# A change to a kernel

A Trainium2 kernel in raw Bass. Each change is traced through the code before it is run; then its result is given, and at the end why.

## The inputs

From the reference program:

~~~python
kernel_name = 'mk_vit_tower_d1_tok_img768_r4_7be031'
~~~

The reference program's inputs, by name, type and shape:

~~~text
x: float32 [8, 3, 128, 128]
L0_tok_W: float32 [192, 768]
L0_tok_b: float32 [192]
L0_attn_wq: float32 [192, 192]
L0_attn_bq: float32 [192]
L0_attn_wk: float32 [192, 192]
L0_attn_bk: float32 [192]
L0_attn_wv: float32 [192, 192]
L0_attn_bv: float32 [192]
L0_attn_wo: float32 [192, 192]
L0_attn_bo: float32 [192]
L0_ffn_phi: float32 [192, 32, 32]
L0_ffn_scale: float32 [1]
L0_ffn_w1: float32 [32, 192, 768]
L0_ffn_b1: float32 [32, 768]
L0_ffn_w2: float32 [32, 768, 192]
L0_ffn_b2: float32 [32, 192]
~~~

## The kernel

This version passes the check below. Parts that the changes do not touch are left out, as marked.

~~~python
import concourse.bass as bass
from concourse import mybir
from contextlib import ExitStack
F32 = mybir.dt.float32
F32R = mybir.dt.float32r
ALU = mybir.AluOpType
ACT = mybir.ActivationFunctionType
AX = mybir.AxisListType
P = 128
B, L, D = 8, 64, 192
DC = D - P
NT = B * L // P
PK = 6
E, S, H = 32, 32, 768
HT = H // P
ROWS = S * B
EG = 4
NG = E // EG
GC = EG * S
# ... lines 20 to 25 stand in the diff
    ctx = ExitStack()
    with ctx:
        def sb(name, shape, dt=F32):
            return ctx.enter_context(nc.sbuf_tensor(name, shape, dt))
        def sem(name):
            return ctx.enter_context(nc.semaphore(name))
        rawA = sb("rawA", [P, EG, H + HT * D + HT])
        rawC = sb("rawC", [DC, EG, H])
        w1h = sb("w1h", [P, 2, H], F32R)
        w1l = sb("w1l", [P, 2, H], F32R)
        w1c = sb("w1c", [P, 2, H], F32R)
        w2s = sb("w2s", [P, 2, HT, 2 * D], F32R)
        xABh = sb("xABh", [P, EG, ROWS], F32R)
# ... lines 39 to 46 left out
        eog = sb("eog", [P, B, D])
        cws = sb("cws", [P, NT, GC])
        cwT = sb("cwT", [P, NT * P])
        dwn = sb("dwn", [P, NT, GC])
        pe_exp = sb("pe_exp", [P, NT, E * S])
        gate = sb("gate", [P, NT, E])
        gexp = sb("gexp", [P, NT, E])
        gateT = sb("gateT", [E, NT * P])
        xnp = sb("xnp", [P, B, D + DC])
        ident = sb("ident", [P, P])
        ones = sb("ones", [P, P])
        mhalf = sb("mhalf", [P, E * S // P])
        h = sb("h", [P, NT, D])
# ... lines 60 to 66 stand in the diff
        bqk_c = sb("bqk_c", [DC, 2])
        phA = sb("phA", [P, E * S])
        phC = sb("phC", [DC, E * S])
        scl = sb("scl", [P, 1])
        b2s = sb("b2s", [E, D])
        st = sb("st", [P, NT, 6])
        mv = sb("mv", [P, NT, 2])
        ve = sb("ve", [P, NT])
        rstd = sb("rstd", [P, NT])
        rve = sb("rve", [P, NT])
        pw = sb("pw", [P, NT, 2])
        pwr = sb("pwr", [P, NT, 2])
        f2n = sb("f2n", [P, NT])
        pss = sb("pss", [P, E * S // P])
        pinv = sb("pinv", [P, E * S // P])
# ... lines 82 to 84 left out
        mE = sb("mE", [P, NT, E])
        nM = sb("nM", [P, NT])
        tE = sb("tE", [P, NT, E])
        sE = sb("sE", [P, NT, E])
        rE = sb("rE", [P, NT, E])
        uE = sb("uE", [P, NT, E])
        uS = sb("uS", [P, NT])
        ru = sb("ru", [P, NT])
        xTs = pe_exp[:, 0:3, :].rearrange("p a n -> p (a n)").rearrange("p (k t) -> p k t", k=PK)
        phsq = pe_exp[:, 3, :]
        wtk = eog[:, 0:PK, :]
        qA, kA = hf[:, 0:512], hf[:, 512:1024]
        qC, kC = hf[0:DC, 1024:1536], hf[0:DC, 1536:2048]
        yA, yC = hf[:, 2048:2560], hf[0:DC, 2560:3072]
        phsqC = hf[0:DC, 2048:3072]
        dsc = phsq.rearrange("p (c n) -> p c n", n=P)
        phAh, phAl = (hh[:, a, 0:4, :].rearrange("p t r -> p (t r)") for a in range(2))
        phCs = hl[:, 0, 0:4, :].rearrange("p t r -> p (t r)")
        uABh, uABl, uCh, uCl = (x[:, 0:2, :].rearrange("p a r -> p (a r)") for x in (xABh, xABl, xCh, xCl))
        prob = cws
        probT = cwT
        R = ctx.enter_context(nc.psum_tensor("R", [P, 4, 512], F32))
        EO = ctx.enter_context(nc.psum_tensor("EO", [P, 2, 512], F32))
        Y = ctx.enter_context(nc.psum_tensor("Y", [P, 2, 512], F32))
        G = 3
        tok_in, bias_in, attn_in, phi_in, b2_in = (sem(n) for n in ("tok_in", "bias_in", "attn_in", "phi_in", "b2_in"))
        w1_in = [sem(f"w1_in{s}") for s in range(EG)]
        w2_in = [sem(f"w2_in{s}") for s in range(EG)]
        eo_in = [sem(f"eo_in{s}") for s in range(EG)]
        out_done = sem("out_done")
        const_up, id_up = sem("const_up"), sem("id_up")
        tok_mm, ve_up, rstd_up, xn1_up = (sem(n) for n in ("tok_mm", "ve_up", "rstd_up", "xn1_up"))
# ... lines 117 to 123 stand in the diff
        lg_mm, lgm_up, lge_up, nM_up, tE_up, rE_up, gate_up, gT_mm, gT_up = (
            sem(n) for n in ("lg_mm", "lgm_up", "lge_up", "nM_up", "tE_up", "rE_up", "gate_up", "gT_mm", "gT_up"))
        link_s = sem("dve_link")
        w1_hi, w1_lo, w2_hi, w2_lo = (sem(n) for n in ("w1_hi", "w1_lo", "w2_hi", "w2_lo"))
        f1_bank, gelu_bank, h_hi, h_hi1, h_lo = (sem(n) for n in ("f1_bank", "gelu_bank", "h_hi", "h_hi1", "h_lo"))
        f2_bank, eo_cp, eo_add = (sem(n) for n in ("f2_bank", "eo_cp", "eo_add"))
        cws_up, cwT_mm, cwT_up, comb = (sem(n) for n in ("cws_up", "cwT_mm", "cwT_up", "comb"))
        dwn_up = sem("dwn_up")
        sl_mm, sl_hi, sl_lo = (sem(n) for n in ("sl_mm", "sl_hi", "sl_lo"))
        block = ctx.enter_context(nc.Block())
        def wait(eng, s, value):
            if not isinstance(value, int) or value > 0:
                eng.wait_ge(s, value)
        def groups(eng, body):
            body(0, True, False)
            with eng.Fori(1, NG - 1) as j:
                body(j, False, False)
            body(NG - 1, False, True)
        def load(slot, e):
            nc.sync.dma_start(rawA[:, slot, 0:H], wA[bass.ds(e, 1), :, 0:H]).then_inc(w1_in[slot], 16)
            nc.sync.dma_start(rawC[:, slot, :], wC[bass.ds(e, 1), :, :]).then_inc(w1_in[slot], 16)
            nc.sync.dma_start(rawA[:, slot, H:], wA[bass.ds(e, 1), :, H:]).then_inc(w2_in[slot], 16)
        def hidden(par, k):
            at = (par * HT + 2 * k) * ROWS
            return hf[:, at:at + 2 * ROWS].rearrange("p (t r) -> p t r", t=2)
        def slot_bank(q):
            return R[:, (G, 0, 1, 2)[q], :].rearrange("p (b n) -> p n b", b=4)
# ... lines 151 to 162 stand in the diff
            sp.dma_start(phC[:, :], phi[P:D, :]).then_inc(phi_in, 16)
# ... lines 164 to 170 stand in the diff
            sp.dma_start(bqk[:, :], bqkAB).then_inc(attn_in, 16)
            sp.dma_start(bqk_c[:, :], bqkC).then_inc(attn_in, 16)
            for e in range(EG):
                load(e, e)
            sp.dma_start(b2s[:, :], b2).then_inc(b2_in, 16)
            def body(j, first, last):
                for i in range(EG):
                    e = j * EG + i
                    for r in range(2):
                        sp.wait_ge(eo_add, e * 2 + (r + 1))
                        if i == 0 and r == 0:
                            wait(sp, comb, j)
                        at = S * i + SB * r
                        sp.dma_start(eog[at:at + SB, :, :], eot[:, r, :]).then_inc(eo_in[i], 16)
                    if not last:
                        sp.wait_ge(w1_lo, e + 1)
                        sp.wait_ge(w2_lo, e + 1)
                        sp.wait_ge(gelu_bank, e * 3 + 3)
                        load(i, e + EG)
            groups(sp, body)
            for t in range(2):
                sp.wait_ge(fin_up, t + 1)
                sp.dma_start(out_v[:, 2 * t:2 * t + 2, :], xn[:, 2 * t:2 * t + 2, :]).then_inc(out_done, 16)
            sp.wait_ge(out_done, 32)
        @block.gpsimd
        def _(pool):
            nc.gpsimd.memset(ident[:, :], 0.0).then_inc(id_up, 1)
            nc.gpsimd.memset(ones[:, :], 1.0).then_inc(const_up, 1)
            nc.gpsimd.memset(mhalf[:, :], -0.5).then_inc(const_up, 1)
            pool.wait_ge(id_up, 1)
            nc.gpsimd.affine_select(out=ident[:, :], in_=ident[:, :], compare_op=ALU.not_equal, fill=1.0, base=0,
                                    pattern=[[-1, P]], channel_multiplier=1).then_inc(id_up, 1)
            nc.gpsimd.memset(prob[:, :, :], 0.0).then_inc(const_up, 1)
            nc.gpsimd.memset(xnp[:, :, :], 0.0).then_inc(const_up, 1)
            pool.wait_ge(const_up, 4)
            pool.wait_ge(phss_up, 1)
            nc.gpsimd.tensor_tensor(pinv[:, :], pss[:, :], mhalf[:, :], ALU.pow).then_inc(pinv_up, 1)
# ... lines 208 to 228 stand in the diff
                return nc.gpsimd.tensor_tensor(
# ... lines 230 to 238 stand in the diff
                    if i == 0:
                        wait(pool, cwT_mm, j)
                        for t in range(NT):
                            x = weights(cws, j, t, gexp)
                        x.then_inc(cws_up, 1)
                    if i == 1 and not last:
                        pool.wait_ge(sl_mm, j * 4 + 4)
                        for t in range(NT):
                            weights(dwn, j + 1, t, rE).then_inc(dwn_up, 1)
            groups(pool, body)
        @block.scalar
        def _(act):
# ... lines 251 to 253 left out
            def w1_split(e, par, slot, grp):
                act.wait_ge(w1_in[slot], grp * 32 + 32)
                wait(act, f1_bank, (e - 2) * 3 + 3 if not isinstance(e, int) or e >= 2 else 0)
                nc.scalar.activation(w1h[:, par, :], rawA[:, slot, 0:H], ACT.Copy).then_inc(w1_hi, 1)
                nc.scalar.activation(w1c[0:DC, par, :], rawC[:, slot, :], ACT.Copy).then_inc(w1_hi, 1)
            def w2_split(e, par, slot, grp):
                act.wait_ge(w2_in[slot], grp * 16 + 16)
                wait(act, f2_bank, (e - 2) * 2 + 2 if not isinstance(e, int) or e >= 2 else 0)
                nc.scalar.activation(w2s[:, par, :, 0:D],
                                     rawA[:, slot, H:H + HT * D].rearrange("p (t d) -> p t d", t=HT),
                                     ACT.Copy).then_inc(w2_hi, 1)
            def gelu(n, par, slot, grp):
                act.wait_ge(w2_in[slot], grp * 16 + 16)
                wait(act, h_lo, (n - 2) * 3 + 3 if not isinstance(n, int) or n >= 2 else 0)
                for k in range(3):
                    act.wait_ge(f1_bank, n * 3 + (k + 1))
                    for m in range(2):
                        t = 2 * k + m
                        at = par * HT * ROWS + t * ROWS
                        g = nc.scalar.activation(hf[:, at:at + ROWS], R[:, k, m * ROWS:(m + 1) * ROWS], ACT.Gelu,
                                                 bias=rawA[:, slot, H + HT * D + t:H + HT * D + t + 1])
                    g.then_inc(gelu_bank, 1)
                act.wait_ge(gelu_bank, n * 3 + 2)
                wait(act, f2_bank, (n - 2) * 2 + 2 if not isinstance(n, int) or n >= 2 else 0)
                nc.scalar.activation(hh[:, par, 2:4, :], hidden(par, 1), ACT.Copy).then_inc(h_hi1, 1)
            def slots_hi(jj):
                for q in range(4):
# ... lines 281 to 290 stand in the diff
                    act.wait_ge(attn_in, 64)
                    act.wait_ge(phss_mm, 1)
                act.wait_ge(qk_mm, t + 1)
                nc.scalar.activation(qA[:, c], R[:, t, 0:P], ACT.Identity, bias=bqk[:, 0:1])
                nc.scalar.activation(qC[:, c], R[0:DC, t, P:2 * P], ACT.Identity, bias=bqk_c[:, 0:1])
                nc.scalar.activation(kA[:, c], R[:, t, 2 * P:3 * P], ACT.Identity, bias=bqk[:, 1:2])
                nc.scalar.activation(kC[:, c], R[0:DC, t, 3 * P:4 * P], ACT.Identity,
                                     bias=bqk_c[:, 1:2]).then_inc(qk_up, 1)
            def exps(t):
                act.wait_ge(nmx_up, t + 1)
                act.wait_ge(const_up, 4)
                for a in range(2):
                    r = slice(L * a, L * a + L)
                    x = nc.scalar.activation(prob[r, t, L * a:L * a + L], R[r, t, L * a:L * a + L], ACT.Exp,
                                             bias=nmx[r, t:t + 1], accum_out=asum[r, t:t + 1])
                x.then_inc(exp_up, 1)
            def pT(t):
                act.wait_ge(pT_mm, t + 1)
                nc.scalar.activation(probT[:, P * t:P * t + P], R[:, t, P:2 * P], ACT.Copy).then_inc(pT_up, 1)
            def yT(t):
                c = slice(P * t, P * t + P)
                act.wait_ge(y_mm, t + 1)
                nc.scalar.activation(yA[:, c], R[:, t, 2 * P:3 * P], ACT.Copy)
# ... lines 314 to 322 stand in the diff
            def logits(t):
                act.wait_ge(lgm_up, t + 1)
# ... lines 325 to 335 stand in the diff
            nc.scalar.activation(gateT[:, :], EO[0:E, 0, :], ACT.Copy).then_inc(gT_up, 1)
            gelu(0, 0, 0, 0)
            def body(j, first, last):
                for i in range(EG):
                    e = j * EG + i
                    more = not (last and i == EG - 1)
                    if not (last and i >= EG - 2):
                        w1_split(e + 2, i % 2, (i + 2) % EG, j + (i + 2) // EG)
                    if more:
                        gelu(e + 1, (i + 1) % 2, (i + 1) % EG, j + (i + 1) // EG)
                    if more:
                        w2_split(e + 1, (i + 1) % 2, (i + 1) % EG, j + (i + 1) // EG)
                    for r in range(2):
                        act.wait_ge(f2_bank, e * 2 + (r + 1))
                        wait(act, eo_add, e * 2 + (r - 1))
                        nc.scalar.activation(eol[:, r, :], EO[:, r, D:2 * D], ACT.Copy).then_inc(eo_cp, 1)
                        if r == 0:
                            if i == 1:
                                act.wait_ge(cwT_mm, j + 1)
                                wait(act, comb, j)
                                nc.scalar.activation(cwT[:, :], R[:, G, :], ACT.Copy).then_inc(cwT_up, 1)
# ... lines 357 to 360 left out
        def _(dve):
            links = [0]
            def link(ins):
                links[0] += 1
                ins.then_inc(link_s, 1)
                dve.wait_ge(link_s, links[0])
            def w1_split(e, par, slot, grp):
                dve.wait_ge(w1_hi, e * 2 + 1)
                nc.vector.tensor_tensor(w1l[:, par, :], rawA[:, slot, 0:H], w1h[:, par, :].bitcast(F32), ALU.subtract)
                dve.wait_ge(w1_hi, e * 2 + 2)
                nc.vector.tensor_tensor(w1c[DC:P, par, :], rawC[:, slot, :], w1c[0:DC, par, :].bitcast(F32),
                                        ALU.subtract).then_inc(w1_lo, 1)
            def w2_split(e, par, slot, grp):
                dve.wait_ge(w2_hi, e + 1)
                nc.vector.tensor_tensor(w2s[:, par, :, D:2 * D],
                                        rawA[:, slot, H:H + HT * D].rearrange("p (t d) -> p t d", t=HT),
                                        w2s[:, par, :, 0:D].bitcast(F32), ALU.subtract).then_inc(w2_lo, 1)
            def h_split(n, par):
                wait(dve, f2_bank, (n - 2) * 2 + 2 if not isinstance(n, int) or n >= 2 else 0)
# ... lines 380 to 382 left out
                def lo(k):
                    nc.vector.tensor_tensor(hl[:, par, 2 * k:2 * k + 2, :], hidden(par, k),
                                            hh[:, par, 2 * k:2 * k + 2, :].bitcast(F32), ALU.subtract).then_inc(h_lo, 1)
                hi(0)
                dve.wait_ge(h_hi, n * 2 + 1)
                lo(0)
                hi(2)
                dve.wait_ge(h_hi1, n + 1)
                lo(1)
                dve.wait_ge(h_hi, n * 2 + 2)
                lo(2)
            def slots_lo(jj):
                for q in range(4):
                    hi, lo = ((xABh, xABl), (xCh, xCl))[q % 2]
# ... lines 397 to 405 stand in the diff
            def norm1(t):
# ... lines 407 to 418 stand in the diff
                    r = slice(L * a, L * a + L)
                    x = nc.vector.tensor_reduce(nmx[r, t:t + 1], R[r, t, L * a:L * a + L], AX.X, ALU.max, negate=True)
                x.then_inc(nmx_up, 1)
            def probs(t):
                dve.wait_ge(exp_up, t + 1)
                link(nc.vector.reciprocal(arec[:, t:t + 1], asum[:, t:t + 1]))
                nc.vector.tensor_scalar(prob[:, t, :], prob[:, t, :], arec[:, t:t + 1], None,
# ... lines 426 to 433 stand in the diff
                link(nc.vector.reciprocal(rve[:, t:t + 1], pw[:, t, 0:1]))
                nc.vector.tensor_scalar(pw[:, t, 1:2], mv[:, t, 1:2], rve[:, t:t + 1], L2_EPS2 / D, ALU.mult,
                                        ALU.max).then_inc(pw_up, 1)
            def norm2(t):
                dve.wait_ge(pwr_up, t + 1)
                link(nc.vector.tensor_scalar(f2n[:, t:t + 1], pwr[:, t, 0:1], pwr[:, t, 1:2], float(D) ** -0.5,
                                             ALU.mult, ALU.mult))
                nc.vector.tensor_scalar(xn[:, t, :], h[:, t, :], mv[:, t, 0:1], f2n[:, t:t + 1], ALU.subtract,
                                        ALU.mult).then_inc(xn2_up, 1)
            def bc(x):
                return x.unsqueeze(2).broadcast_to([P, E, S])
            def less_max(t):
                lg = logit_banks(t).rearrange("p a (e s) -> p (a e) s", s=S)
                dve.wait_ge(lg_mm, t + 1)
                link(nc.vector.tensor_reduce(mE[:, t, :], lg, AX.X, ALU.max))
                nc.vector.tensor_tensor(pe_exp[:, t, :].rearrange("p (e s) -> p e s", s=S), lg, bc(mE[:, t, :]),
                                        ALU.subtract).then_inc(lgm_up, 1)
                nc.vector.tensor_reduce(nM[:, t:t + 1], mE[:, t, :], AX.X, ALU.max, negate=True).then_inc(nM_up, 1)
            def sums(t):
                dve.wait_ge(lge_up, t + 1)
# ... lines 454 to 471 stand in the diff
                                        ALU.subtract).then_inc(phl_up, 1)
# ... lines 473 to 499 stand in the diff
            link(nc.vector.tensor_reduce(uS[:, :], uE[:, :, :], AX.X, ALU.add))
            link(nc.vector.reciprocal(ru[:, :], uS[:, :]))
# ... lines 502 to 507 stand in the diff
                for i in range(EG):
                    e = j * EG + i
                    more = not (last and i == EG - 1)
                    if not (last and i >= EG - 2):
                        w1_split(e + 2, i % 2, (i + 2) % EG, j + (i + 2) // EG)
                    if more:
                        h_split(e + 1, (i + 1) % 2)
                    if more and i != 2:
                        w2_split(e + 1, (i + 1) % 2, (i + 1) % EG, j + (i + 1) // EG)
                    for r in range(2):
                        dve.wait_ge(eo_cp, e * 2 + (r + 1))
                        if not (first and i == 0):
                            dve.wait_ge(eo_in[(i - 1) % EG], (j + 1 if i else j) * EO_IN)
                        nc.vector.tensor_tensor(eot[:, r, :], EO[:, r, 0:D], eol[:, r, :], ALU.add).then_inc(eo_add, 1)
                        if r == 0 and i == 2:
                            if not last:
                                slots_lo(j + 1)
                            w2_split(e + 1, (i + 1) % 2, (i + 1) % EG, j + (i + 1) // EG)
            groups(dve, body)
            dve.wait_ge(comb, NG)
            for t in range(2):
                nc.vector.tensor_tensor(xn[:, 2 * t:2 * t + 2, :],
                                        Y[:, t, 0:2 * D].rearrange("p (a d) -> p a d", a=2),
                                        h[:, 2 * t:2 * t + 2, :], ALU.add).then_inc(fin_up, 1)
        @block.tensor
        def _(pe):
            mm = nc.tensor.matmul
            pe.wait_ge(phsq_up, 1)
            pe.wait_ge(const_up, 4)
            for c in range(E * S // P):
# ... lines 538 to 561 stand in the diff
                pe.wait_ge(attn_in, 64)
                for w in range(2):
                    at = 2 * P * w
                    mm(R[:, t, at:at + P], wat[:, w, 0:P], xT2[:, 0, c], start=True, stop=False)
                    mm(R[:, t, at:at + P], watC[:, w, 0:P], xT2[0:DC, 1, c], start=False, stop=True)
                    mm(R[0:DC, t, at + P:at + 2 * P], wat[:, w, P:D], xT2[:, 0, c], start=True, stop=False)
                    x = mm(R[0:DC, t, at + P:at + 2 * P], watC[:, w, P:D], xT2[0:DC, 1, c], start=False, stop=True)
# ... lines 569 to 576 stand in the diff
                mm(R[:, t, 0:P], qA[:, c], kA[:, c], start=True, stop=False)
                mm(R[:, t, 0:P], qC[:, c], kC[:, c], start=False, stop=True).then_inc(sc_mm, 1)
            def pT(t):
                pe.wait_ge(prob_up, t + 1)
                nc.tensor.transpose(R[:, t, P:2 * P], prob[:, t, :], ident[:, :]).then_inc(pT_mm, 1)
            def yT(t):
                c = slice(P * t, P * t + P)
                pe.wait_ge(pT_up, t + 1)
                pe.wait_ge(v_up, t + 1)
                mm(R[:, t, 2 * P:3 * P], v[:, t, 0:P], probT[:, c], start=True, stop=True)
                mm(R[0:DC, t, 3 * P:4 * P], v[:, t, P:D], probT[:, c], start=True, stop=True).then_inc(y_mm, 1)
# ... lines 588 to 600 stand in the diff
                pe.wait_ge(xnT_up, t + 1)
                wait(pe, lgm_up, t - 1)
                for a in range(2):
                    bank = logit_banks(t)[:, a, :]
                    n = slice(512 * a, 512 * a + 512)
                    mm(bank, uABh[:, c], phAh[:, n], start=True, stop=False)
                    mm(bank, uABh[:, c], phAl[:, n], start=False, stop=False)
                    mm(bank, uABl[:, c], phAh[:, n], start=False, stop=False)
                    mm(bank, uCh[:, c], phCs[:, n], start=False, stop=False)
# ... lines 610 to 619 stand in the diff
                    part = (slice(0, P), slice(P, 2 * P))[q % 2]
                    if q == 0:
                        wait(pe, cwT_up, jj)
                    else:
                        wait(pe, gelu_bank, jj * 12 + (q - 3))
                    for b in range(4):
                        bi = 4 * (q // 2) + b
                        x = mm(R[:, (G, 0, 1, 2)[q], GC * b:GC * b + GC], xnp[:, bi, part],
                               dwn[:, bi // 2, :], start=True, stop=True)
                    x.then_inc(sl_mm, 1)
            def f1(n, par, slot):
                pe.wait_ge(w1_lo, n + 1)
                for k in range(3):
                    wait(pe, gelu_bank, (n - 1) * 3 + (k + 1) if not isinstance(n, int) or n >= 1 else 0)
                    for m in range(2):
                        t = 2 * k + m
                        c = slice(P * t, P * t + P)
                        o = R[:, k, m * ROWS:(m + 1) * ROWS]
                        mm(o, w1h[:, par, c], xABh[:, slot, :], start=True, stop=False)
                        mm(o, w1h[:, par, c], xABl[:, slot, :], start=False, stop=False)
                        mm(o, w1l[:, par, c], xABh[:, slot, :], start=False, stop=False)
                        mm(o, w1c[:, par, c], xCh[:, slot, :], start=False, stop=False)
                        x = mm(o, w1c[:, par, c], xCl[:, slot, :], start=False, stop=True)
                    x.then_inc(f1_bank, 1)
            def f2(e, par, r):
# ... lines 645 to 647 left out
                wait(pe, eo_add, e * 2 + (r - 1))
                for t in range(HT):
                    rows = slice(P * r, P * r + P)
                    mm(EO[:, r, 0:2 * D], hh[:, par, t, rows], w2s[:, par, t, :], start=(t == 0), stop=False)
                    x = mm(EO[:, r, 0:D], hl[:, par, t, rows], w2s[:, par, t, 0:D], start=False, stop=(t == HT - 1))
                x.then_inc(f2_bank, 1)
            def combine(j, last):
# ... lines 655 to 657 left out
                for b in range(B):
                    half, at = L * (b % 2), D * ((b // 2) % 2)
                    x = mm(Y[half:half + L, b // 4, at:at + D], cwT[:, L * b:L * b + L], eog[:, b, :],
                           start=False, stop=last, skip_group_check=True)
                x.then_inc(comb, 1)
            pe.wait_ge(xnp_up, B)
            pe.wait_ge(lgm_up, NT)
            slots(0)
            pe.wait_ge(gate_up, 1)
            for t in range(NT):
                nc.tensor.transpose(EO[0:E, 0, P * t:P * t + P], gate[:, t, :], ident[:, :]).then_inc(gT_mm, 1)
# ... lines 669 to 672 left out
            for t in range(NT):
                mm(Y[:, t // 2, D * (t % 2):D * (t % 2) + D], gateT[:, P * t:P * t + P], b2s[:, :],
                   start=(t % 2 == 0), stop=False, skip_group_check=True)
            def body(j, first, last):
                for i in range(EG):
# ... lines 678 to 685 left out
                    if i == 1:
                        pe.wait_ge(cws_up, j + 1)
                        pe.wait_ge(sl_lo, j * 4 + 4)
                        for t in range(NT):
                            x = nc.tensor.transpose(R[:, G, P * t:P * t + P], cws[:, t, :], ident[:, :])
# ... lines 691 to 696 left out
_INS = ["xT", "wtokT", "rowbias", "wattnAB", "wattnC", "bqkAB", "bqkC", "phi", "scale", "b2", "wA", "wC"]
def kernel(**inputs):
    import numpy as np
    import concourse.bacc as bacc
    from concourse.bass_utils import run_bass_kernel_spmd
    def t(name):
        return np.asarray(inputs[name])
    x = t("x").reshape(B, 3, L, 2, P).transpose(4, 1, 3, 0, 2).reshape(P, PK, B * L)
    wtok = t("L0_tok_W").T.reshape(PK, P, D).transpose(1, 0, 2)
    attn = np.stack([t(f"L0_attn_w{c}").T for c in "qkvo"], axis=1)
    bqk = np.stack([t("L0_attn_bq"), t("L0_attn_bk")], axis=1)
    w1, b1, w2 = t("L0_ffn_w1"), t("L0_ffn_b1"), t("L0_ffn_w2")
    w2p = w2.reshape(E, HT, P, D).transpose(0, 2, 1, 3).reshape(E, P, HT * D)
    b1p = b1.reshape(E, HT, P).transpose(0, 2, 1)
# ... lines 711 to 717 stand in the diff
        "bqkC": bqk[P:],
        "phi": t("L0_ffn_phi").reshape(D, E * S),
        "scale": t("L0_ffn_scale"),
        "b2": t("L0_ffn_b2"),
        "wA": np.concatenate([w1[:, :P, :], w2p, b1p], axis=2),
        "wC": w1[:, P:, :],
    }
    arrays = {k: np.ascontiguousarray(a) for k, a in arrays.items()}
    nc = bacc.Bacc("TRN2", target_bir_lowering=False, num_devices=1)
    args = [nc.dram_tensor(f"{k}_dram", arrays[k].shape, mybir.dt.from_np(arrays[k].dtype), kind="ExternalInput").ap()
            for k in _INS]
    args.append(nc.dram_tensor("out_dram", (B, L, D), F32, kind="ExternalOutput").ap())
# ... lines 730 to 732 left out
~~~

## The check

Each version is built for the chip and then run in the instruction-level simulator with its race detector on. The run must end, and the outputs must be finite and agree with the reference within bounds. A version can fail by a data race, a semaphore race, a deadlock, NaN or inf, wrong values, a read of memory that it has not written, or a refusal by the build. The simulator fills memory that was never written with NaN and refuses most reads of bytes that still belong to an earlier tile.

## Change 1, to the kernel above

~~~diff
--- before.py
+++ after.py
@@ -20,6 +20,7 @@
 EO_IN = 2 * 16
 LN_EPS = 1e-5
 L2_EPS2 = 1e-24
+TILE_US = 8.0
 SB = S // 2
 def vit_block(nc, xT, wtokT, rowbias, wattnAB, wattnC, bqkAB, bqkC, phi, scale, b2, wA, wC, out):
     out_v = out.rearrange("b l d -> (b l) d").rearrange("(t p) d -> p t d", p=P)
@@ -60,7 +61,7 @@
         xn = sb("xn", [P, NT, D])
         xT2 = sb("xT2", [P, 2, NT * P])
         v = sb("v", [P, NT, D])
-        rb = sb("rb", [P, 3, D])
+        rb = sb("rb", [1, 3, D])
         wat = sb("wat", [P, 4, D])
         watC = sb("watC", [DC, 4, D])
         bqk = sb("bqk", [P, 2])
@@ -117,7 +118,7 @@
         t1_mm, x1T_up, qk_mm, v_mm, qk_up, v_up = (sem(n) for n in ("t1_mm", "x1T_up", "qk_mm", "v_mm", "qk_up", "v_up"))
         sc_mm, nmx_up, exp_up, prob_up, pT_mm, pT_up = (sem(n) for n in ("sc_mm", "nmx_up", "exp_up", "prob_up", "pT_mm", "pT_up"))
         y_mm, y_up, o_mm, h2_up, pw_up, pwr_up = (sem(n) for n in ("y_mm", "y_up", "o_mm", "h2_up", "pw_up", "pwr_up"))
-        hb_up, xn2_up, t2_mm, xnT_up, xnp_up, fin_up = (sem(n) for n in ("hb_up", "xn2_up", "t2_mm", "xnT_up", "xnp_up", "fin_up"))
+        h_up, xn2_up, t2_mm, xnT_up, xnp_up, fin_up = (sem(n) for n in ("h_up", "xn2_up", "t2_mm", "xnT_up", "xnp_up", "fin_up"))
         phsq_up, phss_mm, phss_up, pinv_up, dsc_up, dsc_mm, phin_up = (
             sem(n) for n in ("phsq_up", "phss_mm", "phss_up", "pinv_up", "dsc_up", "dsc_mm", "phin_up"))
         phh_up, phl_up, xnh_up = (sem(n) for n in ("phh_up", "phl_up", "xnh_up"))
@@ -151,12 +152,12 @@
         def images(x, half):
             return x[:, :, :].rearrange("p e (s b) -> p (e s) b", b=B)[:, :, 4 * half:4 * half + 4]
         def logit_banks(t):
-            return Y[:, :, :] if t % 2 == 0 else R[:, t - 1:t + 1, :]
+            return Y[:, :, :] if t % 2 == 0 else EO[:, :, :]
         def wave(*stages):
-            for step in range(NT + max(lag for _, lag in stages)):
-                for stage, lag in stages:
-                    if 0 <= step - lag < NT:
-                        stage(step - lag)
+            turns = [(lag + t * TILE_US, stage, t) for stage, lag, tiles in stages for t in tiles]
+            for _, stage, t in sorted(turns, key=lambda turn: turn[0]):
+                stage(t)
+        all_tiles, once = range(NT), range(1)
         @block.sync
         def _(sp):
             sp.dma_start(phA[:, :], phi[0:P, :]).then_inc(phi_in, 16)
@@ -164,7 +165,7 @@
             sp.dma_start(wtk, wtokT).then_inc(tok_in, 16)
             for a in range(2):
                 sp.dma_start(xTs[:, 3 * a:3 * a + 3, :], xT[:, 3 * a:3 * a + 3, :]).then_inc(tok_in, 16)
-            sp.dma_start(rb[:, :, :], rowbias.partition_broadcast(P)).then_inc(bias_in, 16)
+            sp.dma_start(rb[:, :, :], rowbias).then_inc(bias_in, 16)
             sp.dma_start(scl[:, :], scale.partition_broadcast(P)).then_inc(bias_in, 16)
             sp.dma_start(wat[:, :, :], wattnAB).then_inc(attn_in, 16)
             sp.dma_start(watC[:, :, :], wattnC).then_inc(attn_in, 16)
@@ -208,21 +209,18 @@
             def pow1(t):
                 pool.wait_ge(ve_up, t + 1)
                 nc.gpsimd.tensor_tensor(rstd[:, t:t + 1], ve[:, t:t + 1], mhalf[:, 0:1], ALU.pow).then_inc(rstd_up, 1)
+                pool.wait_ge(rstd_up, t + 1)
             def pow2(t):
                 pool.wait_ge(pw_up, t + 1)
                 nc.gpsimd.tensor_tensor(pwr[:, t, :], pw[:, t, :], mhalf[:, 0:2], ALU.pow).then_inc(pwr_up, 1)
+                pool.wait_ge(pwr_up, t + 1)
             def spread(t):
                 pool.wait_ge(xn2_up, t + 1)
                 for a in range(2):
                     r = slice(L * a, L * a + L)
-                    if a:
-                        pool.wait_ge(xnp_up, 2 * t + a)
-                    else:
-                        pool.wait_ge(pwr_up, min(t + 2, NT))
                     nc.gpsimd.tensor_copy(xnp[r, 2 * t + a, 0:D], xn[r, t, :])
                     nc.gpsimd.tensor_copy(xnp[r, 2 * t + a, D:], xn[r, t, P:D]).then_inc(xnp_up, 1)
-                pool.wait_ge(xnp_up, 2 * t + 2)
-            wave((pow1, 0), (pow2, 3), (spread, 4))
+                    pool.wait_ge(xnp_up, 2 * t + a + 1)
             def experts_of(x, j, t):
                 return x[:, t, bass.ds(j * EG, EG)].unsqueeze(2).broadcast_to([P, EG, S])
             def weights(dst, j, t, scales):
@@ -230,9 +228,12 @@
                     dst[:, t, :].rearrange("p (e s) -> p e s", s=S),
                     pe_exp[:, t, bass.ds(j * GC, GC)].rearrange("p (e s) -> p e s", s=S),
                     experts_of(scales, j, t), ALU.mult)
-            for t in range(NT):
+            def first_dwn(t):
                 pool.wait_ge(rE_up, t + 1)
                 weights(dwn, 0, t, rE).then_inc(dwn_up, 1)
+                pool.wait_ge(dwn_up, t + 1)
+            wave((pow1, 1.1, all_tiles), (pow2, 13.3, all_tiles), (spread, 14.8, all_tiles),
+                 (first_dwn, 24.6, all_tiles))
             pool.wait_ge(gate_up, 1)
             def body(j, first, last):
                 for i in range(2):
@@ -281,10 +282,17 @@
                     x = (xABh, xCh)[q % 2]
                     act.wait_ge(sl_mm, jj * 4 + (q + 1))
                     nc.scalar.activation(images(x, q // 2), slot_bank(q), ACT.Copy).then_inc(sl_hi, 1)
+            def tokens(t):
+                act.wait_ge(tok_mm, t + 1)
+                nc.scalar.activation(h[:, t, :], R[:, t, 0:D], ACT.Copy).then_inc(h_up, 1)
+            def values(t):
+                act.wait_ge(v_mm, t + 1)
+                nc.scalar.activation(v[:, t, :], EO[:, t % 2, 2 * P:2 * P + D], ACT.Copy).then_inc(v_up, 1)
             def x1T(t):
                 act.wait_ge(t1_mm, t + 1)
-                nc.scalar.activation(xT2[:, 0, P * t:P * t + P], EO[:, 0, 0:P], ACT.Copy)
-                nc.scalar.activation(xT2[0:DC, 1, P * t:P * t + P], EO[0:DC, 0, P:2 * P], ACT.Copy).then_inc(x1T_up, 1)
+                nc.scalar.activation(xT2[:, 0, P * t:P * t + P], EO[:, t % 2, 0:P], ACT.Copy)
+                nc.scalar.activation(xT2[0:DC, 1, P * t:P * t + P], EO[0:DC, t % 2, P:2 * P],
+                                     ACT.Copy).then_inc(x1T_up, 1)
             def qk(t):
                 c = slice(P * t, P * t + P)
                 if t == 0:
@@ -314,9 +322,9 @@
                 nc.scalar.activation(yC[:, c], R[0:DC, t, 3 * P:4 * P], ACT.Copy).then_inc(y_up, 1)
             def xnT(t):
                 act.wait_ge(t2_mm, t + 1)
-                nc.scalar.activation(uABh[:, P * t:P * t + P], EO[:, 1, 0:P], ACT.Copy)
-                nc.scalar.activation(uCh[:, P * t:P * t + P], EO[:, 1, P:2 * P], ACT.Copy).then_inc(xnh_up, 1)
-            def phi_hi():
+                nc.scalar.activation(uABh[:, P * t:P * t + P], R[:, t, 2 * P:3 * P], ACT.Copy)
+                nc.scalar.activation(uCh[:, P * t:P * t + P], R[:, t, 3 * P:4 * P], ACT.Copy).then_inc(xnh_up, 1)
+            def phi_hi(_):
                 act.wait_ge(phin_up, 1)
                 nc.scalar.activation(phAh, phA[:, :], ACT.Copy)
                 nc.scalar.activation(phCs[0:DC, :], phC[:, :], ACT.Copy).then_inc(phh_up, 1)
@@ -325,11 +333,11 @@
                 nc.scalar.activation(pe_exp[:, t, :], pe_exp[:, t, :], ACT.Exp).then_inc(lge_up, 1)
                 act.wait_ge(nM_up, t + 1)
                 nc.scalar.activation(tE[:, t, :], mE[:, t, :], ACT.Exp, bias=nM[:, t:t + 1]).then_inc(tE_up, 1)
-            def first_weights(t):
-                (lambda: w1_split(0, 0, 0, 0), lambda: w2_split(0, 0, 0, 0), lambda: w1_split(1, 1, 1, 0),
-                 lambda: None)[t]()
-            wave((x1T, 0), (exps, 1), (lambda t: phi_hi() if t == 1 else None, 0), (qk, 0), (pT, 1), (yT, 1),
-                 (xnT, 2), (logits, 2), (first_weights, 1))
+            wave((tokens, 0.2, all_tiles), (x1T, 2.9, all_tiles), (qk, 5.3, all_tiles), (values, 6.3, all_tiles),
+                 (exps, 7.6, all_tiles), (phi_hi, 8.6, once), (pT, 9.4, all_tiles), (yT, 10.4, all_tiles),
+                 (xnT, 15.7, all_tiles), (logits, 21.8, all_tiles),
+                 (lambda _: w1_split(0, 0, 0, 0), 13.0, once), (lambda _: w1_split(1, 1, 1, 0), 18.7, once),
+                 (lambda _: w2_split(0, 0, 0, 0), 27.0, once))
             nc.scalar.preload_act_table(ACT.Gelu)
             slots_hi(0)
             act.wait_ge(gT_mm, NT)
@@ -397,9 +405,8 @@
                     dve.wait_ge(sl_hi, jj * 4 + (q + 1))
                     nc.vector.tensor_tensor(images(lo, q // 2), slot_bank(q), images(hi, q // 2).bitcast(F32),
                                             ALU.subtract).then_inc(sl_lo, 1)
-            def tokens(t):
-                dve.wait_ge(tok_mm, t + 1)
-                link(nc.vector.tensor_tensor(h[:, t, :], R[:, t, 0:D], rb[:, 0, :], ALU.add))
+            def stats1(t):
+                dve.wait_ge(h_up, t + 1)
                 link(nc.vector.bn_stats(st[:, t, :], h[:, t, :]))
                 link(nc.vector.bn_aggr(mv[:, t, :], st[:, t, :]))
                 nc.vector.tensor_scalar(ve[:, t:t + 1], mv[:, t, 1:2], LN_EPS, None, ALU.add).then_inc(ve_up, 1)
@@ -407,12 +414,6 @@
                 dve.wait_ge(rstd_up, t + 1)
                 nc.vector.tensor_scalar(xn[:, t, :], h[:, t, :], mv[:, t, 0:1], rstd[:, t:t + 1], ALU.subtract,
                                         ALU.mult).then_inc(xn1_up, 1)
-            def hbias(t):
-                dve.wait_ge(xn1_up, t + 1)
-                nc.vector.tensor_tensor(h[:, t, :], h[:, t, :], rb[:, 2, :], ALU.add).then_inc(hb_up, 1)
-            def vbias(t):
-                dve.wait_ge(v_mm, t + 1)
-                nc.vector.tensor_tensor(v[:, t, :], EO[:, 0, 2 * P:2 * P + D], rb[:, 1, :], ALU.add).then_inc(v_up, 1)
             def score_max(t):
                 dve.wait_ge(sc_mm, t + 1)
                 for a in range(2):
@@ -426,8 +427,7 @@
                                         ALU.mult).then_inc(prob_up, 1)
             def residual(t):
                 dve.wait_ge(o_mm, t + 1)
-                dve.wait_ge(hb_up, t + 1)
-                link(nc.vector.tensor_tensor(h[:, t, :], EO[:, 1, 2 * P:2 * P + D], h[:, t, :], ALU.add))
+                link(nc.vector.tensor_tensor(h[:, t, :], R[:, t, 0:D], h[:, t, :], ALU.add))
                 link(nc.vector.bn_stats(st[:, t, :], h[:, t, :]))
                 link(nc.vector.bn_aggr(mv[:, t, :], st[:, t, :]))
                 link(nc.vector.tensor_scalar(pw[:, t, 0:1], mv[:, t, 1:2], LN_EPS, None, ALU.add))
@@ -454,18 +454,18 @@
                 link(nc.vector.tensor_reduce(sE[:, t, :], pe_exp[:, t, :].rearrange("p (e s) -> p e s", s=S), AX.X,
                                              ALU.add))
                 nc.vector.reciprocal(rE[:, t, :], sE[:, t, :]).then_inc(rE_up, 1)
-            def phi_diagonals():
+            def phi_diagonals(_):
                 dve.wait_ge(pinv_up, 1)
                 dve.wait_ge(id_up, 2)
                 for c in range(E * S // P):
                     nc.vector.tensor_scalar(dsc[:, c, :], ident[:, :], pinv[:, c:c + 1], scl[:, 0:1], ALU.mult,
                                             ALU.mult).then_inc(dsc_up, 1)
-            def phi_scale():
+            def phi_scale(_):
                 dve.wait_ge(dsc_mm, E * S // P)
                 flat = Y[:, :, :].rearrange("p a n -> p (a n)")
                 nc.vector.tensor_tensor(phA[:, :], flat, phA[:, :], ALU.mult)
                 nc.vector.tensor_tensor(phC[:, :], flat[0:DC, :], phC[:, :], ALU.mult).then_inc(phin_up, 1)
-            def phi_lo():
+            def phi_lo(_):
                 dve.wait_ge(phh_up, 1)
                 nc.vector.tensor_tensor(phAl, phA[:, :], phAh.bitcast(F32), ALU.subtract)
                 nc.vector.tensor_tensor(phCs[DC:P, :], phC[:, :], phCs[0:DC, :].bitcast(F32),
@@ -473,27 +473,17 @@
             def xnT_lo(t):
                 c = slice(P * t, P * t + P)
                 dve.wait_ge(xnh_up, t + 1)
-                nc.vector.tensor_tensor(uABl[:, c], EO[:, 1, 0:P], uABh[:, c].bitcast(F32), ALU.subtract)
-                nc.vector.tensor_tensor(uCl[:, c], EO[:, 1, P:2 * P], uCh[:, c].bitcast(F32),
+                nc.vector.tensor_tensor(uABl[:, c], R[:, t, 2 * P:3 * P], uABh[:, c].bitcast(F32), ALU.subtract)
+                nc.vector.tensor_tensor(uCl[:, c], R[:, t, 3 * P:4 * P], uCh[:, c].bitcast(F32),
                                         ALU.subtract).then_inc(xnT_up, 1)
-            def first_weights(t):
-                (lambda: None, lambda: w1_split(0, 0, 0, 0), lambda: w2_split(0, 0, 0, 0),
-                 lambda: w1_split(1, 1, 1, 0))[t]()
             dve.wait_ge(phss_mm, 1)
             nc.vector.tensor_scalar(pss[:, :], Y[:, 0, 0:E * S // P], L2_EPS2, None, ALU.max).then_inc(phss_up, 1)
             dve.wait_ge(bias_in, 32)
-            tokens(0)
-            tokens(1)
-            norm1(0)
-            wave((lambda t: phi_diagonals() if t == 0 else None, 0),
-                 (score_max, 1), (probs, 1),
-                 (lambda t: tokens(t + 2) if t + 2 < NT else None, 0),
-                 (lambda t: norm1(t + 1) if t + 1 < NT else None, 0),
-                 (hbias, 0),
-                 (vbias, 0),
-                 (lambda t: phi_scale() if t == 0 else None, 0),
-                 (xnT_lo, 2), (residual, 1), (lambda t: phi_lo() if t == 0 else None, 1), (norm2, 1),
-                 (less_max, 2), (sums, 2), (first_weights, 1))
+            wave((stats1, 0.5, all_tiles), (norm1, 1.8, all_tiles), (phi_diagonals, 2.5, once), (phi_scale, 5.0, once),
+                 (score_max, 7.1, all_tiles), (probs, 8.4, all_tiles), (phi_lo, 10.5, once),
+                 (residual, 11.8, all_tiles), (norm2, 14.1, all_tiles), (xnT_lo, 16.2, all_tiles),
+                 (less_max, 19.2, all_tiles), (sums, 23.0, all_tiles),
+                 (lambda _: w1_split(0, 0, 0, 0), 14.8, once), (lambda _: w1_split(1, 1, 1, 0), 18.8, once))
             dve.wait_ge(tE_up, NT)
             dve.wait_ge(rE_up, NT)
             link(nc.vector.tensor_tensor(uE[:, :, :], sE[:, :, :], tE[:, :, :], ALU.mult))
@@ -502,6 +492,7 @@
             rub = ru[:, :].unsqueeze(2).broadcast_to([P, NT, E])
             nc.vector.tensor_tensor(gate[:, :, :], uE[:, :, :], rub, ALU.mult)
             nc.vector.tensor_tensor(gexp[:, :, :], tE[:, :, :], rub, ALU.mult).then_inc(gate_up, 1)
+            w2_split(0, 0, 0, 0)
             slots_lo(0)
             h_split(0, 0)
             def body(j, first, last):
@@ -538,24 +529,27 @@
                 mm(Y[:, 0, c:c + 1], phsq[:, P * c:P * c + P], ones[:, 0:1], start=True, stop=False)
                 x = mm(Y[:, 0, c:c + 1], phsqC[:, P * c:P * c + P], ones[0:DC, 0:1], start=False, stop=True)
             x.then_inc(phss_mm, 1)
+            def bias(bank, k):
+                return mm(bank, ones[0:1, :], rb[0:1, k, :], start=False, stop=True)
             def tok(t):
                 for k in range(PK):
-                    x = mm(R[:, t, 0:D], xTs[:, k, P * t:P * t + P], wtk[:, k, :], start=(k == 0), stop=(k == PK - 1))
-                x.then_inc(tok_mm, 1)
+                    mm(R[:, t, 0:D], xTs[:, k, P * t:P * t + P], wtk[:, k, :], start=(k == 0), stop=False)
+                if t == 0:
+                    pe.wait_ge(bias_in, 32)
+                bias(R[:, t, 0:D], 0).then_inc(tok_mm, 1)
             def transposes(bank, src, t, done):
                 nc.tensor.transpose(bank[:, 0:P], src[:, t, 0:P], ident[:, :])
                 nc.tensor.transpose(bank[0:DC, P:2 * P], src[:, t, P:D], ident[:, :]).then_inc(done, 1)
-            def norm_rows(t):
-                if t == 0:
-                    pe.wait_ge(phss_up, 1)
-                    for c8 in range(E * S // P):
-                        pe.wait_ge(dsc_up, c8 + 1)
-                        mm(Y[:, c8 // 4, P * (c8 % 4):P * (c8 % 4) + P], ones[:, :], dsc[:, c8, :],
-                           start=True, stop=True).then_inc(dsc_mm, 1)
+            def norm_rows(_):
+                pe.wait_ge(phss_up, 1)
+                for c in range(E * S // P):
+                    pe.wait_ge(dsc_up, c + 1)
+                    mm(Y[:, c // 4, P * (c % 4):P * (c % 4) + P], ones[:, :], dsc[:, c, :],
+                       start=True, stop=True).then_inc(dsc_mm, 1)
             def t1(t):
                 pe.wait_ge(xn1_up, t + 1)
-                wait(pe, v_up, t)
-                transposes(EO[:, 0, :], xn, t, t1_mm)
+                wait(pe, v_up, t - 1)
+                transposes(EO[:, t % 2, 0:2 * P], xn, t, t1_mm)
             def qk(t):
                 c = slice(P * t, P * t + P)
                 pe.wait_ge(x1T_up, t + 1)
@@ -569,8 +563,10 @@
                 x.then_inc(qk_mm, 1)
             def vv(t):
                 c = slice(P * t, P * t + P)
-                mm(EO[:, 0, 2 * P:2 * P + D], xT2[:, 0, c], wat[:, 2, :], start=True, stop=False)
-                mm(EO[:, 0, 2 * P:2 * P + D], xT2[0:DC, 1, c], watC[:, 2, :], start=False, stop=True).then_inc(v_mm, 1)
+                bank = EO[:, t % 2, 2 * P:2 * P + D]
+                mm(bank, xT2[:, 0, c], wat[:, 2, :], start=True, stop=False)
+                mm(bank, xT2[0:DC, 1, c], watC[:, 2, :], start=False, stop=False)
+                bias(bank, 1).then_inc(v_mm, 1)
             def scores(t):
                 c = slice(P * t, P * t + P)
                 pe.wait_ge(qk_up, t + 1)
@@ -588,13 +584,14 @@
             def proj(t):
                 c = slice(P * t, P * t + P)
                 pe.wait_ge(y_up, t + 1)
-                wait(pe, xnT_up, t)
-                mm(EO[:, 1, 2 * P:2 * P + D], yA[:, c], wat[:, 3, :], start=True, stop=False)
-                mm(EO[:, 1, 2 * P:2 * P + D], yC[:, c], watC[:, 3, :], start=False, stop=True).then_inc(o_mm, 1)
+                bank = R[:, t, 0:D]
+                mm(bank, yA[:, c], wat[:, 3, :], start=True, stop=False)
+                mm(bank, yC[:, c], watC[:, 3, :], start=False, stop=False)
+                bias(bank, 2).then_inc(o_mm, 1)
             def t2(t):
                 pe.wait_ge(xn2_up, t + 1)
-                mm(EO[DC:P, 1, P:2 * P], xn[:, t, P:D], ident[:, :], start=True, stop=True)
-                transposes(EO[:, 1, :], xn, t, t2_mm)
+                mm(R[DC:P, t, 3 * P:4 * P], xn[:, t, P:D], ident[:, :], start=True, stop=True)
+                transposes(R[:, t, 2 * P:4 * P], xn, t, t2_mm)
             def logits(t):
                 c = slice(P * t, P * t + P)
                 pe.wait_ge(phl_up, 1)
@@ -610,10 +607,9 @@
                     x = mm(bank, uCl[:, c], phCs[:, n], start=False, stop=True)
                 x.then_inc(lg_mm, 1)
             pe.wait_ge(tok_in, 48)
-            tok(0)
-            tok(1)
-            wave((t1, 0), (scores, 1), (lambda t: tok(t + 2) if t + 2 < NT else None, 0), (norm_rows, 0),
-                 (qk, 0), (pT, 1), (vv, 0), (t2, 2), (yT, 1), (proj, 1), (logits, 2))
+            wave((tok, -3.0, all_tiles), (t1, 2.3, all_tiles), (norm_rows, 3.0, once), (qk, 3.4, all_tiles),
+                 (vv, 5.1, all_tiles), (scores, 6.5, all_tiles), (pT, 9.0, all_tiles), (yT, 9.8, all_tiles),
+                 (proj, 10.9, all_tiles), (t2, 14.9, all_tiles), (logits, 16.8, all_tiles))
             def slots(jj):
                 pe.wait_ge(dwn_up, jj * NT + NT)
                 for q in range(4):
@@ -711,7 +707,7 @@
     arrays = {
         "xT": x,
         "wtokT": wtok,
-        "rowbias": np.stack([t("L0_tok_b"), t("L0_attn_bv"), t("L0_attn_bo")]),
+        "rowbias": np.stack([t("L0_tok_b"), t("L0_attn_bv"), t("L0_attn_bo")])[None],
         "wattnAB": attn[:P],
         "wattnC": attn[P:],
         "bqkAB": bqk[:P],
~~~

### Trace

1. Hunks in order.
- `TILE_US = 8.0` is added.
- `rb` becomes `[1, 3, D]`. Semaphore `hb_up` becomes `h_up`.
- `logit_banks` for odd t moves from `R[:, t-1:t+1]` to `EO[:, :, :]`.
- `wave` sorts turns by `lag + t*8`.
- The `rb` DMA loses its broadcast.
- Pool gains own-completion waits, `first_dwn` and a new wave.
- ACT gains `tokens` (R to h) and `values` (EO to v). `x1T` reads `EO[:, t%2]`, `xnT` reads `R[:, t, 256:512]`, and there is a new wave.
- DVE has `stats1` in place of `tokens`, loses `hbias` and `vbias`, and `residual` reads `R[:, t, 0:D]`. Its wave is new and `w2_split(0)` comes later.
- PE gains `bias` matmuls with K=1. t1/vv go to EO bank t%2 and proj/t2 to R bank t. Its wave is new.
- The host adds `[None]` to rowbias.

2. Bias operands. `mm(bank, ones[0:1, :], rb[0:1, k, :], start=False, stop=True)` gives a [128,192] output from K=1, both operands at partition 0 in SBUF, both F32. `ones` is covered by `pe.wait_ge(const_up, 4)` before any tok, and `rb` by `pe.wait_ge(bias_in, 32)` in tok(0). The host array is now [1,3,192], matching the tile. In `tok` only k=0 has `start=True`, so the bias adds onto the sum. The three biases are added exactly once each. Legal, and closed.

3. Could the new sort deadlock? Follow the keys for one tile: tok -3, tokens 0.2, stats1 0.5, pow1 1.1, norm1 1.8, t1 2.3, x1T 2.9, qk 3.4, qk (ACT) 5.3, scores 6.5, score_max 7.1, exps 7.6, probs 8.4, pT 9.0/9.4, yT 9.8/10.4, proj 10.9, residual 11.8, pow2 13.3, norm2 14.1, t2 14.9, xnT 15.7, xnT_lo 16.2, logits 16.8, less_max 19.2, ACT logits 21.8, sums 23.0, first_dwn 24.6. Every producer has a smaller key than its consumer. The side chains hold too: vv 5.1 to values 6.3 to yT 9.8; diagonals 2.5, norm_rows 3.0, phi_scale 5.0, phi_hi 8.6, phi_lo 10.5, logits 16.8. Weights go 13.0 to 14.8 and 18.7 to 18.8. Cross-tile waits (`v_up, t-1` and `lgm_up, t-1`) point at tile t-2. All engines run in increasing key order, so no cycle forms.

4. PE order written out: tok0, t1_0, norm_rows, qk0, tok1 (5.0), vv0, scores0, pT0, yT0, t1_1 (10.3), proj0, qk1, tok2 (13.0), vv1, scores1, t2_0 (14.9), logits0 (16.8), pT1, yT1, t1_2 (18.3), proj1, qk2, tok3 (21.0), vv2 (21.1), scores2, t2_1, logits1 (24.8), pT2, yT2, t1_3 (26.3), proj2, qk3, vv3 and so on. Note that tok3 now follows logits0.

5. tok3 reads `xTs[:, k, P*t:P*t+P]`, and `xTs` is `pe_exp[:, 0:3, :]` seen as [P, 6, 512]. Row 0 of `pe_exp` (1024 elements) holds k=0 and k=1 for all tokens. Who writes row 0? `less_max(0)`: `nc.vector.tensor_tensor(pe_exp[:, t, :]..., lg, bc(mE...), ALU.subtract)`, at key 19.2 on DVE. Its waits are `dve.wait_ge(lg_mm, t + 1)`, that is lg_mm >= 1, given by logits0 at PE position 16.8.

6. Does anything hold less_max(0) until tok3 has read? DVE turns before 19.2 include stats1(2) at 16.5 (h_up >= 3, from tok2), norm1(2) at 17.8 and w1_split(1) at 18.8. score_max(1) at 15.1 and probs(1) at 16.4 rest on scores1. The first DVE turn that waits for PE work behind tok3 is score_max(2) at 23.1, after less_max(0). tok3 itself has no wait in its body, since the `bias_in` wait applies to t == 0 only. Before it PE passes pT1 (prob_up 2), yT1 (pT_up 2, v_up 2), t1_2 (xn1_up 3), proj1 (y_up 2) and qk2 (x1T_up 3). ACT turns behind those are yT(1) at 18.4 and x1T(2) at 18.9, both before ACT logits(0) at 21.8, so none carries lgm_up. The write of `pe_exp[:, 0, :]` and the tok3 read of k=0,1 are unordered in both directions. In the old wave, tok(3) ran at step 1 and logits at step 2, so the alias was dead by then.

7. In time, PE must pass yT1, an ACT copy for y_up and the x1T copy before tok3, while DVE needs only lg_mm, so the overwrite can well come first. Tile 3's tokens would then use logits in place of image data.

8. EO, now shared with odd logits. Is vv2's output in bank 0 safe from logits1? logits1 waits `xnT_up` >= 2, from xnT_lo(1), which waits xnh_up 2 from ACT xnT(1) at 23.7. values(2) at 22.3 precedes that on ACT, a strict FIFO engine by the Trainium skill's VectorE/ScalarE queue notes. That side closes.

9. The opposite side: t1_3 at 26.3 writes `EO[:, 1, 0:2*P]` after logits1 filled EO. The reader is less_max(1), DVE key 27.2. t1_3 waits xn1_up >= 4 and v_up >= 2. norm1(3) has key 25.8, before less_max(1), so xn1_up reaches 4 without it. The intervening pT2 and yT2 wait prob_up 3 (probs(2), 24.4), pT_up 3 (ACT 25.4) and v_up 3, none after less_max(1). So t1_3 may overwrite logits that DVE is reading, in the same bank and quadrants. The Trainium skill's PSUM page calls a TensorE write beside a VectorE read of one bank × quadrant a collision. This is a second race.

10. The remaining R reuse: proj(t) on bank t follows y_up(t), with the scores already read by exps before it. t2 follows xn2_up, which comes after residual's read. xnT_lo follows xnh_up. These close. logits2 on Y waits lgm_up >= 1, and logits3 on EO waits lgm_up >= 2, with values(3) at 30.3 ahead of xnT(3). They close too.

11. Weighing: the build side and the semaphore counts hold, and no cycle exists. Two unordered pairs exist on every schedule as missing edges: `pe_exp` row 0 (tok3 against less_max(0)), reached first, and EO bank 1 (t1_3 against less_max(1)). Wrong values would follow from either, but the race detector should report the unordered access first. The forecast is a data race.

Verdict before the run: it fails with a data race (chance of passing: 3 in 100).

### Result

The version failed with a data race.

~~~text
RaceCondition: Single-core race (core 0)
WRITE(pe_exp) without proper synchronization with prior op READ(pe_exp) which is PE instruction #111, but this WRITE is only synchronized with PE instructions through #97.
Prior Instruction I-1845 :  PE Matmult out=[dt.float32@R_set+1536:[[2048, 128], [1, 192]]] in=[dt.float32@eog_set:[[1536, 128], [1, 192]], dt.float32@pe_exp_set+384:[[4096, 128], [1, 128]]] start_tensor_calc=True stop_tensor_calc=False tile_size=(128, 128) tile_position=(0, 0) 
Current Instruction I-1183 : DVE TensorTensor wait:S[dve_link]>=15 out=[dt.float32@pe_exp_set:[[4096, 128], [1, 1024]]] in=[dt.float32@Y_set:[[1024, 128], [1, 1024]], dt.float32@mE_set:[[128, 128], [1, 32], [0, 32]]] op=AluOpType.subtract  update:S[lgm_up]++1
~~~

## Trying a fix

Step 6 names this pair: `I-1845` is tok3's k=0 matmul, reading `pe_exp_set+384` (3 × 128) into R bank 3, and `I-1183` is `less_max(0)`. tok3 must precede logits0, whose `lg_mm` then covers its read; step 9's EO overwrite needs `lgm_up` at 2.

~~~diff
--- before.py
+++ after.py
@@ -550,4 +550,6 @@
                 pe.wait_ge(xn1_up, t + 1)
                 wait(pe, v_up, t - 1)
+                if t == NT - 1:
+                    pe.wait_ge(lgm_up, 2)
                 transposes(EO[:, t % 2, 0:2 * P], xn, t, t1_mm)
             def qk(t):
@@ -608,5 +610,5 @@
                 x.then_inc(lg_mm, 1)
             pe.wait_ge(tok_in, 48)
-            wave((tok, -3.0, all_tiles), (t1, 2.3, all_tiles), (norm_rows, 3.0, once), (qk, 3.4, all_tiles),
+            wave((tok, -8.0, all_tiles), (t1, 2.3, all_tiles), (norm_rows, 3.0, once), (qk, 3.4, all_tiles),
                  (vv, 5.1, all_tiles), (scores, 6.5, all_tiles), (pT, 9.0, all_tiles), (yT, 9.8, all_tiles),
                  (proj, 10.9, all_tiles), (t2, 14.9, all_tiles), (logits, 16.8, all_tiles))
~~~

tok3 moves to key 16.0, ahead of logits0 at 16.8, so `lg_mm` covers its reads; its R bank has no earlier user. t1_3 now waits for `less_max(1)`, whose DVE predecessors need only PE turns before t1_3, so no cycle forms. The main risk is another reuse hazard hidden behind the first report, in lines not printed; the printed reuses of R, Y and EO appear ordered. Chance of passing: 84 in 100.

The patched version passed the check.

The pass confirms that the patch cures the fault; the patched version was not run on a chip. The `lgm_up` wait is a true order that the code demands, but no run tested it alone. It gives up the overlap of t1_3 and the PE turns behind it with `less_max(1)`. The new lag also moves tok1 and tok2 earlier, which the fault did not require.

## Why change 1 failed

The Trainium skill's overview gives the deciding rule: engines run in parallel and are ordered only by semaphores. Before the change, DVE `tokens(3)` waited for `tok_mm` 4 in wave step 1, ahead of `less_max(0)` in step 2, and odd logits did not use EO. On a chip, DVE could overwrite tile 3's input too; not run.

The trace in hindsight. The forecast was right, and steps 5 and 6 decided it.

Step 7 is false in "DVE needs only lg_mm": DVE's w1_split(1) at 18.8 comes first and waits for `w1_hi` 3 and 4. ACT supplies those after yT(1), so they carry PE progress through the PE's yT(1). That still does not reach tok3.

Step 11 is false in "Two unordered pairs exist". At least a third exists: vv3, PE key 29.1, also writes EO bank 1 with no wait that reaches `less_max(1)`. The wait in t1_3 covers it, since vv3 follows on the PE.

The second fault, of step 9, was not reported by the failing run. By the code it is real, and the patched version closes it.

Steps 5 and 6 rest on printed lines. The claims of steps 3 and 11 that no cycle exists also lean on left-out lines, such as the producer of `phsq_up`.

To carry over. When a change reorders stages across engines, list each buffer that is a view of another or that gains a second user, and check that the last read of the old contents is ordered before the first write of the new. Where the two are on different engines, that takes a semaphore wait at the writer or before it in its queue, directly or through other engines.
